# Pacing of the second batch's row sends from the Pool queue into the sorted buffer

A Trainium2 kernel in raw Bass, reviewed for correctness before it was run.

## The reference

~~~python
import numpy as np
import jax
import jax.numpy as jnp
def _softmax(x, axis=-1):
    return jax.nn.softmax(x, axis=axis)
def _gelu(x):
    return jax.nn.gelu(x, approximate=True)
def _silu(x):
    return jax.nn.silu(x)
def _sigmoid(x):
    return jax.nn.sigmoid(x)
def _layernorm(x, axis=-1, eps=1e-05):
    m = jnp.mean(x, axis=axis, keepdims=True)
    v = jnp.var(x, axis=axis, keepdims=True)
    return (x - m) / jnp.sqrt(v + eps)
def _scatter_add(tgt, idx, src, axis=0):
    return tgt.at[idx].add(src)
def _segment_sum(src, seg, n):
    return jax.ops.segment_sum(src, seg, n)
kernel_name = 'mk_seq_postln_d1_jaxref_r8_cdbf9e'
def setup_inputs(seed: int=0):
    np.random.seed(seed)
    _w = jnp.asarray
    def _L0_attn_setup():
        import jax, jax.numpy as jnp
        import numpy as np
        N_HEADS = 16
        HEAD_DIM = 64
        DIM = 128
        BATCH = 2
        SEQ = 256
        key = jax.random.key(seed)
        ks = jax.random.split(key, 6)
        hd = N_HEADS * HEAD_DIM
        scale_in = 1.0 / np.sqrt(DIM)
        scale_out = 1.0 / np.sqrt(hd)
        return {'x': jax.random.normal(ks[0], (BATCH, SEQ, DIM), dtype=jnp.float32), 'Wq': jax.random.normal(ks[1], (DIM, hd), dtype=jnp.float32) * scale_in, 'Wk': jax.random.normal(ks[2], (DIM, hd), dtype=jnp.float32) * scale_in, 'Wv': jax.random.normal(ks[3], (DIM, hd), dtype=jnp.float32) * scale_in, 'Wo': jax.random.normal(ks[4], (hd, DIM), dtype=jnp.float32) * scale_out, 'bo': jnp.zeros((DIM,), dtype=jnp.float32)}
    _L0_attn_in = _L0_attn_setup()
    def _L0_ffn_setup():
        import jax, jax.numpy as jnp
        import numpy as np
        TOP_K = 2
        key = jax.random.key(seed)
        k1, k2, k3, k4 = jax.random.split(key, 4)
        B, S, H, F, E = (2, 256, 128, 352, 8)
        hidden_states = jax.random.normal(k1, (B, S, H), dtype=jnp.float32)
        wqkv = jax.random.normal(k2, (3 * E, H), dtype=jnp.float32) * 0.02
        w1 = jax.random.normal(k3, (E, 2 * F, H), dtype=jnp.float32) * 0.02
        w2 = jax.random.normal(k4, (E, H, F), dtype=jnp.float32) * 0.02
        return {'hidden_states': hidden_states, 'wqkv': wqkv, 'w1': w1, 'w2': w2}
    _L0_ffn_in = _L0_ffn_setup()
    _d = {'L0_attn_x': _L0_attn_in['x'], 'L0_attn_Wq': _L0_attn_in['Wq'], 'L0_attn_Wk': _L0_attn_in['Wk'], 'L0_attn_Wv': _L0_attn_in['Wv'], 'L0_attn_Wo': _L0_attn_in['Wo'], 'L0_attn_bo': _L0_attn_in['bo'], 'L0_ffn_wqkv': _L0_ffn_in['wqkv'], 'L0_ffn_w1': _L0_ffn_in['w1'], 'L0_ffn_w2': _L0_ffn_in['w2']}
    _x0 = _d['L0_attn_x']
    _d['L0_attn_x'] = jax.random.normal(jax.random.fold_in(jax.random.key(seed), 1), (2, 1024, 128), dtype=_x0.dtype)
    del _x0
    return _d
def reference(L0_attn_x, L0_attn_Wq, L0_attn_Wk, L0_attn_Wv, L0_attn_Wo, L0_attn_bo, L0_ffn_wqkv, L0_ffn_w1, L0_ffn_w2):
    def _L0_attn_ref(x, Wq, Wk, Wv, Wo, bo):
        import jax, jax.numpy as jnp
        import numpy as np
        N_HEADS = 16
        HEAD_DIM = 64
        DIM = 128
        BATCH = 2
        SEQ = 256
        b, s, _ = x.shape
        q = (x @ Wq).reshape(b, s, N_HEADS, HEAD_DIM)
        k = (x @ Wk).reshape(b, s, N_HEADS, HEAD_DIM)
        v = (x @ Wv).reshape(b, s, N_HEADS, HEAD_DIM)
        dot = jnp.einsum('bihd,bkhd->bhik', q, k)
        w = jax.nn.softmax(dot / jnp.sqrt(jnp.float32(HEAD_DIM)), axis=-1)
        a = jnp.einsum('bhij,bjhd->bihd', w, v)
        a = a.reshape(b, s, N_HEADS * HEAD_DIM)
        return a @ Wo + bo
    def _L0_ffn_ref(hidden_states, wqkv, w1, w2):
        import jax, jax.numpy as jnp
        import numpy as np
        TOP_K = 2
        b, s, h = hidden_states.shape
        E = w1.shape[0]
        mixed = hidden_states @ wqkv.T
        q, k, v = jnp.split(mixed, 3, axis=-1)
        q = q.astype(jnp.float32)
        k = k.astype(jnp.float32)
        v = v.astype(jnp.float32)
        attn = jax.nn.softmax(q[..., :, None] * k[..., None, :], axis=-1)
        logits = jnp.einsum('bsej,bsj->bse', attn, v).reshape(-1, E)
        top_logits, idx = jax.lax.top_k(logits, TOP_K)
        scores = jax.nn.softmax(top_logits.astype(jnp.float32), axis=-1).astype(hidden_states.dtype)
        N = b * s
        x = hidden_states.reshape(N, h)
        token_ids = jnp.repeat(jnp.arange(N), TOP_K)
        expert_ids = idx.reshape(-1)
        x_rep = x[token_ids]
        out = jnp.zeros_like(x_rep)
        for e in range(E):
            h1 = x_rep @ w1[e].T
            a, g = jnp.split(h1, 2, axis=-1)
            he = jax.nn.silu(a) * g @ w2[e].T
            out = out + jnp.where((expert_ids == e)[:, None], he, jnp.zeros((), out.dtype))
        out = out * scores.reshape(-1, 1)
        combined = out.reshape(N, TOP_K, h).sum(axis=1)
        return combined.reshape(b, s, h)
    x = L0_attn_x
    x = _layernorm(x + _L0_attn_ref(x, L0_attn_Wq, L0_attn_Wk, L0_attn_Wv, L0_attn_Wo, L0_attn_bo), axis=-1)
    x = _layernorm(x + _L0_ffn_ref(x, L0_ffn_wqkv, L0_ffn_w1, L0_ffn_w2), axis=-1)
    return x
_drawn_inputs = setup_inputs
def setup_inputs(seed=0):
    import zlib
    import numpy as np
    out = dict(_drawn_inputs(seed))
    spreads = {'L0_attn_bo': (0.0, 0.1)}
    factors = {'L0_ffn_wqkv': 8.0, 'L0_ffn_w1': 8.0, 'L0_ffn_w2': 8.0}
    for name, (base, spread) in spreads.items():
        noise = np.random.default_rng([zlib.crc32(name.encode()), seed]).standard_normal(out[name].shape)
        drawn = base * np.exp(spread * noise) if base else spread * noise
        out[name] = jnp.asarray(drawn.astype(out[name].dtype))
    for name, factor in factors.items():
        out[name] = (out[name] * factor).astype(out[name].dtype)
    return out
~~~

## The kernel before

This version passed the check below.

Parts that the change does not touch are left out, as marked.

~~~python
from contextlib import ExitStack
import concourse.bass as bass
from concourse import mybir
ALU = mybir.AluOpType
ACT = mybir.ActivationFunctionType
AX = mybir.AxisListType
F32 = mybir.dt.float32
F32R = mybir.dt.float32r
F16 = mybir.dt.float16
I32 = mybir.dt.int32
P = 128
B, S, D = 2, 1024, 128
H, HD = 16, 64
E, F = 8, 352
T = B * S // P
TB = S // P
PAIRS = B * H // 2
VW = 2 * HD + 1
EPS = 1e-5
SCALE = HD ** -0.5
EXP_BIAS = 4.0
V_TOP = 32768.0
QK_TOP = 4096.0
XW_TOP = 16384.0
MAX_UNIT = 32768.0
QK_UNIT = QK_TOP / (D * XW_TOP * XW_TOP)
V_UNIT = V_TOP / (D * XW_TOP * XW_TOP)
CH = 8
PCH = 2 * CH
HALF = PAIRS // 2
LEAD_S = 3
LEAD_M = 14
PRO_MISC = 9
PRO_V = T
assert LEAD_M + 2 == PRO_V
JOBS = {0: ("values", 0), 1: ("maxima", 1), 2: ("project", 0), 4: ("project", 1), 6: ("project", 2), 8: ("project", 3),
        10: ("maxima", 0), 11: ("turn", 0), 12: ("add", 0), 13: ("turn", 1), 14: ("add", 1), 15: ("values", 1)}
FRONT_JOBS = {(9, 15): ("turnx", 0), (10, 9): ("turnx", 1), (10, 15): ("mix", 0), (11, 0): ("mix", 1), (13, 0): ("rank", 0)}
FRONT_WORK = (("vector", 9, 0, "statistics", 0), ("vector", 9, 0, "statistics", 1), ("vector", 9, 1, "statistics", 2),
# ... lines 40 to 55 left out
SEND_AT = {divmod(PCH * 14 + (8 * n) // 3, PCH): n for n in range(12)}
LATE_WORK = {0: (("values", 0),), 1: (("sums", 1), ("ratio", 0), ("best", 0), ("margin", 0)),
# ... lines 58 to 61 left out
LATE_RANK = 6
LATE_LOGITS = 3
LATE_SEND = 8
FRONT_SCALAR = {(11, 10): "products", (12, 5): "logits"}
PIECES = ((0, 3), (3, 6), (6, 8))
PAD = 4
NBB = T + E - 1
ROW = D + 2
NOWHERE = 1 << 20
F_CHUNKS = [(0, 128), (128, 128), (256, 96)]
# ... lines 72 to 98 left out
class Front:
    def __init__(self, nc, ctx, y, v):
        sb = lambda name, shape, dt: ctx.enter_context(nc.sbuf_tensor(name, shape, dt))
        sem = lambda name: ctx.enter_context(nc.semaphore(name))
# ... lines 103 to 143 left out
        self.s_part = [{"vector": sem("s_vector_part"), "pool": sem("s_pool_part"), "scalar": sem("s_scalar_part")},
                       {"vector": sem("s_late_part")}]
        self.s_sent = [sem("s_sent0"), sem("s_sent1")]
        self.steps = {"vector": 0, "pool": 0}
    def then(self, engine, name, ins):
# ... lines 149 to 166 left out
FRONT_CONSTANTS = 9
# ... lines 168 to 197 left out
HALF_ONE = 0x5F3759DF
REFINED = 3
# ... lines 200 to 350 left out
def send_row(nc, f, io, b, n):
    t, slot = divmod(n, 2)
    nc.gpsimd.indirect_dma_start(
        io["sorted"][:, :], bass.IndirectOffsetOnAxis(f.where_i[:, b, slot, t:t + 1], 0),
        f.rows[b][:, slot, t, :], None).then_inc(f.s_sent[b], 16)
def front_mix(nc, f, out, tiles):
    for i in tiles:
# ... lines 358 to 369 left out
def attention(nc, io, mem):
    f = mem["front"]
    with ExitStack() as ctx:
        sb = lambda name, shape, dt: ctx.enter_context(nc.sbuf_tensor(name, shape, dt))
        sem = lambda name: ctx.enter_context(nc.semaphore(name))
# ... lines 375 to 402 left out
        sps = ctx.enter_context(nc.psum_tensor("sps", [P, 2, 1024], F32))
        mps = ctx.enter_context(nc.psum_tensor("mps", [P, 1024], F32))
        pair_bank = ctx.enter_context(nc.psum_tensor("pair_bank", [P, 2, 512], F32))
        ops, misc = pair_bank[:, 0, :], pair_bank[:, 1, :]
        early_mps = [mps[:], pair_bank[:].rearrange("p n c -> p (n c)")]
        O = ops[:, 0:4 * (HD + 1)].rearrange("p (q c) -> p q c", c=HD + 1)
# ... lines 409 to 928 left out
def mixture(nc, io, mem):
    f = mem["front"]
    YB = 16
    FINAL = NBB + 8
    PARTS = 8 + REFINED
    with ExitStack() as ctx:
        sb = lambda name, shape, dt: ctx.enter_context(nc.sbuf_tensor(name, shape, dt))
        sem = lambda name: ctx.enter_context(nc.semaphore(name))
# ... lines 937 to 952 left out
        bank = ctx.enter_context(nc.psum_tensor("bank", [P, 8, 512], F32))
# ... lines 954 to 975 left out
        def _(sp):
# ... lines 977 to 981 left out
            def fetch_block(i):
                sp.dma_start(xb[:, i % NBB, :], io["sorted"][i * P:(i + 1) * P, :]).then_inc(s_xb[i % NBB], 16)
            def fetch_home(k):
                sp.dma_start(back[:, 4 * k:4 * k + 4], io["home"][4 * k * 2 * P:(4 * k + 4) * 2 * P, :].rearrange(
                    "(t p s) d -> p t s d", p=P, s=2)).then_inc(s_back[k], 16)
            out = io["out"].rearrange("b (t p) d -> p (b t) d", p=P)
            def store(k):
                sp.wait_ge(s_final, min(4 * k + 4, T - 2))
                if k == 3:
                    sp.wait_ge(s_final_dve, 1)
                sp.dma_start(out[:, 4 * k:4 * k + 4, :], y[:, 4 * k:4 * k + 4, :]).then_inc(s_out, 16)
            sp.wait_ge(f.s_sent[0], 16 * 2 * TB)
            for i in range(NBB):
                fetch_block(i)
            sp.wait_ge(f.s_sent[1], 16 * 2 * TB)
            for i in range(NBB, B * NBB):
                sp.wait_ge(s_gone[i - NBB], 16)
                fetch_block(i)
            fetch_home(0)
            fetch_home(1)
            store(0)
            store(1)
            for k in range(NBB):
                sp.wait_ge(s_gone[k], 32)
            fetch_home(2)
            fetch_home(3)
            store(2)
            store(3)
            sp.wait_ge(s_out, 16 * (T // 4))
        @block.tensor
        def _(pe):
            for half in range(2):
                for q in range(4):
                    tr = nc.tensor.transpose(bank[:, half, q * P:(q + 1) * P], mem["ao"][:, 1, 4 * half + q, :],
                                             mem["ident"][:])
                tr.then_inc(s_ao, 1)
            for half in range(2):
                pe.wait_ge(s_aoT, half + 1)
                for q in range(4):
                    mm = nc.tensor.matmul(bank[:, 3 + half, q * D:(q + 1) * D], aoT[:, half, q * P:(q + 1) * P],
                                          mem["wo"][:, 1, :], start=True, stop=True)
                mm.then_inc(s_wout, 1)
            for half in range(2):
                pe.wait_ge(s_normed[half], 1)
                for q in range(4):
                    tr = nc.tensor.transpose(tps[:, half, q * P:(q + 1) * P], y[:, TB + 4 * half + q, :], mem["ident"][:])
                tr.then_inc(s_turn, 1)
            pe.wait_ge(f.s_wg, 16)
            for half in range(2):
                pe.wait_ge(s_taken, half + 1)
                mm = front_mix(nc, f, mps, range(4 * half, 4 * half + 4))
            mm.then_inc(s_mixmm, 1)
            def turn_block(i):
                pe.wait_ge(s_xb[i % NBB], 16 * (i // NBB) + 16)
                if i >= 2:
                    pe.wait_ge(s_xlo, i - 1)
                nc.tensor.transpose(x_of(i), xb[:, i % NBB, 0:D], mem["ident"][:]).then_inc(s_xt, 1)
            def hidden(i, owner_of):
                pe.wait_ge(s_xlo, i + 1)
                if i >= 2:
                    pe.wait_ge(s_he, i - 1)
                for out, o in ((a_of(i), 0), (g_of(i), F)):
                    w_hi = w1_hi[:, bass.ds(owner_of, 1), o:o + F].rearrange("p e f -> p (e f)")
                    w_lo = w1_lo[:, bass.ds(owner_of, 1), o:o + F].rearrange("p e f -> p (e f)")
                    nc.tensor.matmul(out, x_hi[:, i % 2, :], w_hi, start=True, stop=False)
                    nc.tensor.matmul(out, x_hi[:, i % 2, :], w_lo, start=False, stop=False)
                    mm = nc.tensor.matmul(out, x_lo[:, i % 2, :], w_hi, start=False, stop=True)
                mm.then_inc(s_h, 1)
            def turn_hidden(i):
                pe.wait_ge(s_he, i + 1)
                if i >= 1:
                    pe.wait_ge(s_heT, i)
                for c, (off, n) in enumerate(F_CHUNKS):
                    tr = nc.tensor.transpose(heT_bank[0:n, c * P:(c + 1) * P], he[:, i % 2, off:off + n], mem["ident"][:])
                tr.then_inc(s_het, 1)
            def down(i, owner_of):
                if i >= 1:
                    pe.wait_ge(s_yb, i)
                if i == LATE_RANK:
                    f.wait_part(pe, 1, "count", 0)
                    front_rank(nc, f, rank_bank).then_inc(s_rank, 1)
                pe.wait_ge(s_heT, i + 1)
                if i == LATE_RANK:
                    pe.wait_ge(s_ranked, 1)
                for c, (off, n) in enumerate(F_CHUNKS):
                    w = w2[0:n, bass.ds(owner_of, 1), c, :].rearrange("p e d -> p (e d)")
                    mm = nc.tensor.matmul(y_bank, heT[0:n, i % 2, c * P:(c + 1) * P], w, start=(c == 0),
                                          stop=(c == len(F_CHUNKS) - 1))
                mm.then_inc(s_ymm, 1)
            f.wait_part(pe, 0, "owner", 1)
            pe.wait_ge(s_mixed, 1)
            turn_block(0)
            turn_block(1)
            pe.wait_ge(s_wlo, E)
            pe.wait_ge(s_w2, 16 * 2 * E)
            owners = {}
            for i in range(B * NBB + 2):
                if i == NBB:
                    f.wait_part(pe, 1, "owner", 1)
                if i < B * NBB:
                    owners[i] = pe.value_load(f.owner_i[0:1, i:i + 1], min_val=0, max_val=E - 1)
                    hidden(i, owners[i])
                if i + 2 < B * NBB:
                    turn_block(i + 2)
                if 1 <= i < B * NBB + 1:
                    turn_hidden(i - 1)
                if i >= 2:
                    down(i - 2, owners[i - 2])
        @block.scalar
        def _(act):
            def high_weights(e):
                nc.scalar.copy(w1_hi[:, e, :], w1[:, e, :]).then_inc(s_whi, 1)
            act.wait_ge(f.s_w1, 16 * E)
            high_weights(0)
            for half in range(2):
                act.wait_ge(s_ao, half + 1)
                nc.scalar.activation(aoT[:, half, :], bank[:, half, :], ACT.Copy,
                                     scale=mem["vinv"][:, 0:1]).then_inc(s_aoT, 1)
            for e in range(1, E):
                high_weights(e)
            act.wait_ge(s_spread, 1)
            nc.scalar.activation(f.rstd[:, TB:], f.mv[:, TB:, 1], ACT.Sqrt, bias=EPS).then_inc(s_root, 1)
            act.wait_ge(s_shifted, 1)
            for t in range(TB, TB + 4):
                ins = nc.scalar.activation(y[:, t, :], y[:, t, :], ACT.Identity, bias=f.shift[:, t:t + 1],
                                           scale=f.rstd[:, t:t + 1])
            ins.then_inc(s_normed[0], 1)
            for half in range(2):
                act.wait_ge(s_turn, half + 1)
                nc.scalar.copy(f.x1T[:, half * 512:(half + 1) * 512], tps[:, half, :]).then_inc(s_taken, 1)
            act.wait_ge(s_mixmm, 1)
            nc.scalar.copy(f.mixed[:].rearrange("p t c -> p (t c)"), mps).then_inc(s_mixed, 1)
            front_exp(nc, act, f, 1, "products")
            def take_block(i):
                act.wait_ge(s_xt, i + 1)
                if i >= 2:
                    act.wait_ge(s_h, i - 1)
                nc.scalar.copy(x_hi[:, i % 2, :], x_of(i)).then_inc(s_xhi, 1)
            def silus(i):
                act.wait_ge(s_h, i + 1)
                if i >= 2:
                    act.wait_ge(s_he, i - 1)
                nc.scalar.activation(silu[:, i % 2, :], a_of(i), ACT.Silu).then_inc(s_silu, 1)
            def take_hidden(i):
                act.wait_ge(s_het, i + 1)
                if i >= 2:
                    act.wait_ge(s_ymm, i - 1)
                nc.scalar.copy(heT[:, i % 2, 0:2 * P], heT_bank[:, 0:2 * P])
                nc.scalar.copy(heT[0:F - 2 * P, i % 2, 2 * P:], heT_bank[0:F - 2 * P, 2 * P:]).then_inc(s_heT, 1)
            def weigh(i):
                act.wait_ge(s_ymm, i + 1)
                if i >= YB:
                    act.wait_ge(s_gone[(i - YB) % NBB], 16 * ((i - YB) // NBB + 1))
                nc.scalar.activation(yb[:, i % YB, :], y_bank, ACT.Copy,
                                     scale=xb[:, i % NBB, D + 1:D + 2]).then_inc(s_yb, 1)
            def apply_norm(t):
                act.wait_ge(s_ready, 1)
                nc.scalar.activation(y[:, t, :], y[:, t, :], ACT.Identity, bias=f.shift[:, t:t + 1],
                                     scale=f.rstd[:, t:t + 1]).then_inc(s_final, 1)
            take_block(0)
            take_block(1)
            for i in range(B * NBB + 2):
                if i < B * NBB:
                    silus(i)
                if i + 2 < B * NBB:
                    take_block(i + 2)
                if 1 <= i < B * NBB + 1:
                    take_hidden(i - 1)
                if i >= 2:
                    weigh(i - 2)
                if i == LATE_LOGITS:
                    front_exp(nc, act, f, 1, "logits")
                if FINAL + PARTS <= i < FINAL + PARTS + TB // 2:
                    apply_norm(2 * (i - FINAL - PARTS))
                    apply_norm(2 * (i - FINAL - PARTS) + 1)
            for k in (2, 3):
                act.wait_ge(s_spread, k)
                nc.scalar.activation(f.rstd[:, 4 * k:4 * k + 4], f.mv[:, 4 * k:4 * k + 4, 1], ACT.Sqrt,
                                     bias=EPS).then_inc(s_root, 1)
            for k in (2, 3):
                act.wait_ge(s_shifted, k)
                for t in range(4 * k, 4 * k + (4 if k == 2 else 2)):
                    nc.scalar.activation(y[:, t, :], y[:, t, :], ACT.Identity, bias=f.shift[:, t:t + 1],
                                         scale=f.rstd[:, t:t + 1]).then_inc(s_final, 1)
        @block.gpsimd
        def _(pool):
            for n in range(len(SEND_AT), 2 * TB):
                send_row(nc, f, io, 0, n)
            row_ids(nc, f, 1, s_ids)
            for slot in range(2):
                for half in range(2):
                    pool.wait_ge(s_normed[half], 1)
                    nc.gpsimd.tensor_copy(f.rows[1][:, slot, 4 * half:4 * half + 4, 0:D],
                                          y[:, TB + 4 * half:TB + 4 * half + 4, :]).then_inc(s_rows1, 1)
            def send_rows():
                pool.wait_ge(s_ids, 2)
                pool.wait_ge(s_rows1, 4)
                f.wait_part(pool, 1, "weight", 0)
                f.wait_part(pool, 1, "where", 1)
                for n in range(2 * TB):
                    send_row(nc, f, io, 1, n)
            for i in range(B * NBB):
                if i == LATE_SEND:
                    send_rows()
                pool.wait_ge(s_yb, i + 1)
                nc.gpsimd.indirect_dma_start(
                    io["home"][:, :], bass.IndirectOffsetOnAxis(xb[:, i % NBB, D:D + 1].bitcast(I32), 0),
                    yb[:, i % YB, :], None, bounds_check=2 * T * P - 1, oob_is_err=False).then_inc(s_gone[i % NBB], 16)
        @block.vector
        def _(dve):
            def add_output(half):
                tiles = slice(TB + 4 * half, TB + 4 * half + 4)
                dve.wait_ge(s_wout, half + 1)
                f.then(dve, "vector", nc.vector.tensor_tensor(y[:, tiles, :], bank[:, 3 + half, :].rearrange(
                    "p (q d) -> p q d", q=4), y[:, tiles, :], ALU.add))
            def low_weights(e):
                dve.wait_ge(s_whi, e + 1)
                nc.vector.tensor_tensor(w1_lo[:, e, :], w1[:, e, :], w1_hi[:, e, :], ALU.subtract).then_inc(s_wlo, 1)
            then = lambda ins: f.then(dve, "vector", ins)
            part = lambda kind, k=0: front_part(nc, dve, "vector", f, 1, kind, k)
            def factors(tiles, n):
                dve.wait_ge(s_root, n)
                then(nc.vector.reciprocal(f.rstd[:, tiles], f.rstd[:, tiles]))
                then(nc.vector.scalar_tensor_tensor(out=f.shift[:, tiles], in0=f.mv[:, tiles, 0], scalar=-1.0,
                                                    in1=f.rstd[:, tiles], op0=ALU.mult, op1=ALU.mult))
            def apply_here(tiles):
                for t in tiles:
                    ins = nc.vector.tensor_scalar(y[:, t, :], y[:, t, :], f.rstd[:, t:t + 1], f.shift[:, t:t + 1],
                                                  ALU.mult, ALU.add)
                return ins
            low_weights(0)
            add_output(0)
            then(statistics_of(nc, f, range(TB, TB + 4)))
            add_output(1)
            then(statistics_of(nc, f, range(TB + 4, T)))
            spread_of(nc, f, range(TB, T)).then_inc(s_spread, 1)
            low_weights(1)
            factors(slice(TB, T), 1)
            nc.vector.tensor_copy(f.square[:, 0:1], f.shift[:, TB:TB + 1]).then_inc(s_shifted, 1)
            apply_here(range(TB + 4, T)).then_inc(s_normed[1], 1)
            for e in range(2, E):
                low_weights(e)
            dve.wait_ge(s_mixed, 1)
            part("multiply")
            part("top")
            part("subtract")
            def take_ranks():
                dve.wait_ge(s_rank, 1)
                nc.vector.tensor_copy(f.ranked[:], rank_bank).then_inc(s_ranked, 1)
                dve.wait_ge(s_ranked, 1)
            def split_block(i):
                dve.wait_ge(s_xhi, i + 1)
                nc.vector.tensor_tensor(x_lo[:, i % 2, :], x_of(i), x_hi[:, i % 2, :], ALU.subtract).then_inc(s_xlo, 1)
            def gated(i):
                dve.wait_ge(s_silu, i + 1)
                if i >= 2:
                    dve.wait_ge(s_het, i - 1)
                nc.vector.tensor_tensor(he[:, i % 2, :], silu[:, i % 2, :], g_of(i), ALU.mult).then_inc(s_he, 1)
            def final_part(b, step):
                if step < 4:
                    k, slot = 2 * b + step // 2, step % 2
                    group = slice(4 * k, 4 * k + 4)
                    dve.wait_ge(s_back[k], 16)
                    f.then(dve, "vector", nc.vector.tensor_tensor(y[:, group, :], y[:, group, :], back[:, group, slot, :], ALU.add))
                if step in (4, 5):
                    k = 2 * b + step - 4
                    then(statistics_of(nc, f, range(4 * k, 4 * k + 4)))
                if step == 6:
                    then(spread_of(nc, f, range(b * TB, (b + 1) * TB)))
                if step >= 7:
                    if step == 7:
                        then(nc.vector.tensor_scalar(f.mv[:, b * TB:(b + 1) * TB, 1], f.mv[:, b * TB:(b + 1) * TB, 1],
                                                     EPS, None, ALU.add))
                        then(halve_of(nc, f, slice(b * TB, (b + 1) * TB)))
                    then(root_of(nc, nc.vector, then, f, slice(b * TB, (b + 1) * TB), step - 7))
                if step == PARTS - 1:
                    shift_of(nc, nc.vector, then, f, slice(b * TB, (b + 1) * TB)).then_inc(s_ready, 1)
            split_block(0)
            split_block(1)
            part("sums", 0)
            part("invert")
            for i in range(B * NBB):
                gated(i)
                if i + 2 < B * NBB:
                    split_block(i + 2)
                for kind, k in LATE_WORK.get(i, ()):
                    if (kind, k) == ("over", 0):
                        take_ranks()
                    part(kind, k)
                if FINAL <= i < FINAL + PARTS:
                    final_part(0, i - FINAL)
            for k in (2, 3):
                final_part(1, 2 * (k - 2))
                final_part(1, 2 * (k - 2) + 1)
                final_part(1, 2 + k)
                spread_of(nc, f, range(4 * k, 4 * k + 4)).then_inc(s_spread, 1)
                if k == 3:
                    factors(slice(8, 12), 2)
                    nc.vector.tensor_copy(f.square[:, 0:1], f.shift[:, 8:9]).then_inc(s_shifted, 1)
            factors(slice(12, 16), 3)
            nc.vector.tensor_copy(f.square[:, 0:1], f.shift[:, 12:13]).then_inc(s_shifted, 1)
            apply_here((14, 15)).then_inc(s_final_dve, 1)
def bass_transformer_layer_moe(nc, x, xT, Wq, Wk, Wv, Wo, bo, wqkvT, w1T, w2T, out):
    io = dict(x=x, xT=xT, Wq=Wq, Wk=Wk, Wv=Wv, Wo=Wo, bo=bo, wqkvT=wqkvT, w1T=w1T, w2T=w2T, out=out)
    io["sorted"] = nc.dram_tensor("sorted", [B * NBB * P, ROW], F32, kind="Internal").ap()
    io["home"] = nc.dram_tensor("home", [2 * T * P, D], F32, kind="Internal").ap()
    with ExitStack() as ctx:
        sb = lambda name, shape, dt: ctx.enter_context(nc.sbuf_tensor(name, shape, dt))
        mem = {
            "pad": sb("pad", [P, ROW], F32),
            "s_padded": ctx.enter_context(nc.semaphore("s_padded")),
            "ident": sb("ident", [P, P], F32),
            "y": sb("y", [P, T, D], F32),
            "ao": sb("ao", [P, 2, TB, P], F32),
            "wo": sb("wo", [P, 2, D], F32),
            "vinv": sb("vinv", [P, 1], F32),
            "flat": sb("v", [P, T * H * VW], F16),
            "s_ids": ctx.enter_context(nc.semaphore("s_ids")),
        }
        mem["v"] = mem["flat"][:].rearrange("p (t h c) -> p t h c", t=T, h=H)
        mem["front"] = Front(nc, ctx, mem["y"], mem["flat"])
        attention(nc, io, mem)
        mixture(nc, io, mem)
def kernel(L0_attn_x, L0_attn_Wq, L0_attn_Wk, L0_attn_Wv, L0_attn_Wo, L0_attn_bo, L0_ffn_wqkv, L0_ffn_w1, L0_ffn_w2):
    import numpy as np
    import concourse.bacc as bacc
    from concourse.bass_utils import run_bass_kernel_spmd
    x = np.ascontiguousarray(L0_attn_x)
    ins = {
        "x": x,
        "xT": np.ascontiguousarray(x.reshape(B * S, D).T),
        "Wq": L0_attn_Wq, "Wk": L0_attn_Wk, "Wv": L0_attn_Wv, "Wo": L0_attn_Wo, "bo": L0_attn_bo,
        "wqkvT": np.ascontiguousarray(np.asarray(L0_ffn_wqkv).T),
        "w1T": np.ascontiguousarray(np.asarray(L0_ffn_w1).transpose(0, 2, 1)),
        "w2T": np.ascontiguousarray(np.asarray(L0_ffn_w2).transpose(0, 2, 1)),
    }
    nc = bacc.Bacc("TRN2", target_bir_lowering=False, num_devices=1)
    arrays, args = {}, []
    for name, a in ins.items():
        a = np.ascontiguousarray(a)
        arrays[f"in_{name}"] = a
        args.append(nc.dram_tensor(f"in_{name}", a.shape, mybir.dt.from_np(a.dtype), kind="ExternalInput").ap())
    args.append(nc.dram_tensor("out_0", (B, S, D), F32, kind="ExternalOutput").ap())
    bass_transformer_layer_moe(nc, *args)
    r = run_bass_kernel_spmd(nc, [arrays], core_ids=[0])
    return r.results[0]["out_0"]
~~~

## The change

The second batch's sixteen indirect DMAs, which scatter token rows into `sorted`, used to be issued back to back from GpSimd. The change paces them, so that from the third send on the queue first waits on the batch's send semaphore and only about two sends are outstanding at a time. The home scatters that share the Pool queue should then meet fewer queued descriptors. The rows sent, their destinations and the total count that SP waits for stay the same.

~~~diff
--- before.py
+++ after.py
@@ -1178,8 +1178,10 @@
                 pool.wait_ge(s_rows1, 4)
                 f.wait_part(pool, 1, "weight", 0)
                 f.wait_part(pool, 1, "where", 1)
                 for n in range(2 * TB):
+                    if n >= 2:
+                        pool.wait_ge(f.s_sent[1], 16 * (n - 1))
                     send_row(nc, f, io, 1, n)
             for i in range(B * NBB):
                 if i == LATE_SEND:
                     send_rows()
~~~

## The check

The check is the build for the chip, then a run in the instruction-level simulator with its race detector on. The run must end, and the outputs must be finite and agree with the reference within bounds. The ways it can end:

A. it passes
B. a data race: two accesses to the same memory (SBUF, PSUM or DRAM) that nothing orders, a PSUM bank conflict among them
C. a semaphore race: a wait that different increments can meet, or an increment or clear that is not ordered with a wait and can change what the wait sees
D. deadlock or hang: instructions wait on each other for ever, whether the build finds the cycle, the simulator stops, or the run times out
E. NaN or inf turns up in an output or on the way
F. wrong values: finite, but they differ from the reference by more than the check allows
G. a read of memory that was never written or still holds another tile's data, or an access out of bounds
H. the build refuses the kernel: no space, an operand or instruction that the hardware rules do not allow, or a check of the builder such as low-precision accumulation
I. the chip stops the program with an error

## The review, before the run

**Scope.** Only `send_rows()` in the Pool block changes. With `TB` = 8 the loop runs n = 0..15. Each trip issues one indirect DMA that adds 16 to `f.s_sent[1]`. From n = 2 a trip first runs `pool.wait_ge(f.s_sent[1], 16 * (n - 1))`.

**Counts and deadlock.** At trip n, sends 0..n-1 have been issued, so the semaphore can reach 16n, and the wait asks for 16(n-1). At n = 2 that is 16 of 32; at n = 15 it is 224 of 240. Every wait can be met by DMAs already issued, which need nothing further from Pool. The final total is still 256, which is what `sp.wait_ge(f.s_sent[1], 16 * 2 * TB)` expects. In the visible code only `send_row` with b = 1 raises this semaphore; the sends of batch 0 use `s_sent[0]`. The pause delays home scatters and so `s_gone`. `weigh` needs those only from i = 16 (`YB`), and the pause ends by itself. No cycle.

**Data.** Each send reads its own slice of `f.rows[1]` and its own column of `where_i`, guarded by `s_ids`, `s_rows1` and the two `wait_part` calls, all unchanged. The sends go to the same rows of `sorted` as before. SP reads the second half of `sorted` only after all 256 increments, when every send has landed. The new waits protect no buffer, so values, shapes, finiteness and initialisation are as in the passing version.

**What the new wait means (least trust).** It names an intermediate value of a semaphore shared by two DMAs in flight. At n = 2, sends 0 and 1 are both outstanding and the wait asks for 16. Send 0 alone can supply that, or send 1 alone, or 8 engine completions from each. Nothing orders the two, since both were issued without a wait between them.

Being on one Pool queue does not help. The Trainium skill's DMA: Bandwidth & Descriptors page says that the engines serving a DMA finish independently. It warns that a threshold on a semaphore shared by two in-flight DMAs can be passed on the later one's increments.

The pattern repeats on all 14 waits. At n = 3, value 32 is wanted from three issued sends. The wait at n = 2 did not establish that send 0 was done, so sends 0, 1 and 2 may all still be contributing. The wait therefore does not even identify which send has finished.

**Comparison with the rest of the kernel.** Every other visible DMA wait avoids this. `s_xb[i % NBB]` and `s_gone[i % NBB]` are one semaphore per slot, and the second use of a slot is issued only after the first has been consumed: `sp.wait_ge(s_gone[i - NBB], 16)` precedes the refetch. `s_back[k]` is one per group. `s_out`, `s_w2`, `f.s_w1` and both existing `s_sent` waits ask for the full total. Partial counts on `s_final`, `s_h` and `s_yb` are fed by one compute engine in order. The changed loop alone waits for a partial sum of unordered DMA increments.

**Could it still pass?** It passes if the detector treats DMAs of one queue as completing in order, or ignores waits that guard no memory. The result would then be right. A detector that checks which increments can satisfy a wait should stop at the first such wait, n = 2. Two alternating semaphores, each waited to its full count before reuse, would give the same pacing cleanly.

**Other checks.** There is no new PSUM or SBUF access, so no bank conflict or space problem. A wait on Pool for a semaphore raised by its own DMAs builds.

Chances: A 14%, B 2%, C 79%, D 2%, E 0.5%, F 0.5%, G 0.5%, H 1%, I 0.5%.

Forecast: C.

## The result

The version failed with a semaphore race.

~~~text
SemaphoreRace: Pool (I-17295) waits for semaphore $113 s_sent1 >= 16, which can be met by Pool (I-17289) (incremented it to 16) and also by Pool (I-17292) (incremented it to 32): on hardware the wait may pass after either.
~~~

## The repair

A later version passed the same check. Against the failing version:

~~~diff
--- before.py
+++ after.py
@@ -137,19 +137,19 @@
         self.where_i = sb("where_i", [P, B, 2, TB], I32)
         self.passed = sb("passed", [1, NBB, E], F32)
         self.owner = sb("owner", [1, NBB], F32)
         self.owner_i = sb("owner_i", [1, B * NBB], I32)
         self.rows = [sb("rows0", [P, 2, TB, ROW], F32)]
         self.s_wg, self.s_w1, self.s_const, self.s_gexp = sem("s_wg"), sem("s_w1"), sem("s_const"), sem("s_gexp")
         self.s_chain = {"vector": sem("s_vector_chain"), "pool": sem("s_pool_chain")}
         self.s_part = [{"vector": sem("s_vector_part"), "pool": sem("s_pool_part"), "scalar": sem("s_scalar_part")},
                        {"vector": sem("s_late_part")}]
-        self.s_sent = [sem("s_sent0"), sem("s_sent1")]
+        self.s_sent = [sem("s_sent0"), sem("s_sent1_even"), sem("s_sent1_odd")]
         self.steps = {"vector": 0, "pool": 0}
     def then(self, engine, name, ins):
         self.steps[name] += 1
         ins.then_inc(self.s_chain[name], 1)
         engine.wait_ge(self.s_chain[name], self.steps[name])
     def number(self, kind, k):
         return [work[3:] for work in FRONT_WORK].index((kind, k))
     def parts_before(self, b, name, number):
         if b == 1:
@@ -346,19 +346,19 @@
     last.then_inc(f.s_part[b][name], 1)
 def front_at(nc, engine, name, f, pp, s):
     for on, pair, step, kind, k in FRONT_WORK:
         if (on, pair, step) == (name, pp, s):
             front_part(nc, engine, name, f, 0, kind, k)
 def send_row(nc, f, io, b, n):
     t, slot = divmod(n, 2)
     nc.gpsimd.indirect_dma_start(
         io["sorted"][:, :], bass.IndirectOffsetOnAxis(f.where_i[:, b, slot, t:t + 1], 0),
-        f.rows[b][:, slot, t, :], None).then_inc(f.s_sent[b], 16)
+        f.rows[b][:, slot, t, :], None).then_inc(f.s_sent[b and 1 + n % 2], 16)
 def front_mix(nc, f, out, tiles):
     for i in tiles:
         mm = nc.tensor.matmul(out[:, i * 3 * E:(i + 1) * 3 * E], f.x1T[:, i * P:(i + 1) * P], f.wg[:], start=True, stop=True)
     return mm
 def front_rank(nc, f, out):
     nc.tensor.matmul(out[:, 0:TB * E], f.before[:], f.chosen[:, PAD:, :].rearrange("p t e -> p (t e)"),
                      start=True, stop=False)
     nc.tensor.matmul(out[:, 0:TB * E], f.ones[:], f.cum[:, 0, PAD - 1:PAD + TB - 1, :].rearrange("p t e -> p (t e)"),
                      start=False, stop=True)
@@ -987,19 +987,20 @@
             out = io["out"].rearrange("b (t p) d -> p (b t) d", p=P)
             def store(k):
                 sp.wait_ge(s_final, min(4 * k + 4, T - 2))
                 if k == 3:
                     sp.wait_ge(s_final_dve, 1)
                 sp.dma_start(out[:, 4 * k:4 * k + 4, :], y[:, 4 * k:4 * k + 4, :]).then_inc(s_out, 16)
             sp.wait_ge(f.s_sent[0], 16 * 2 * TB)
             for i in range(NBB):
                 fetch_block(i)
-            sp.wait_ge(f.s_sent[1], 16 * 2 * TB)
+            sp.wait_ge(f.s_sent[1], 16 * TB)
+            sp.wait_ge(f.s_sent[2], 16 * TB)
             for i in range(NBB, B * NBB):
                 sp.wait_ge(s_gone[i - NBB], 16)
                 fetch_block(i)
             fetch_home(0)
             fetch_home(1)
             store(0)
             store(1)
             for k in range(NBB):
                 sp.wait_ge(s_gone[k], 32)
@@ -1174,19 +1175,19 @@
                     nc.gpsimd.tensor_copy(f.rows[1][:, slot, 4 * half:4 * half + 4, 0:D],
                                           y[:, TB + 4 * half:TB + 4 * half + 4, :]).then_inc(s_rows1, 1)
             def send_rows():
                 pool.wait_ge(s_ids, 2)
                 pool.wait_ge(s_rows1, 4)
                 f.wait_part(pool, 1, "weight", 0)
                 f.wait_part(pool, 1, "where", 1)
                 for n in range(2 * TB):
                     if n >= 2:
-                        pool.wait_ge(f.s_sent[1], 16 * (n - 1))
+                        pool.wait_ge(f.s_sent[1 + n % 2], 16 * (n // 2))
                     send_row(nc, f, io, 1, n)
             for i in range(B * NBB):
                 if i == LATE_SEND:
                     send_rows()
                 pool.wait_ge(s_yb, i + 1)
                 nc.gpsimd.indirect_dma_start(
                     io["home"][:, :], bass.IndirectOffsetOnAxis(xb[:, i % NBB, D:D + 1].bitcast(I32), 0),
                     yb[:, i % YB, :], None, bounds_check=2 * T * P - 1, oob_is_err=False).then_inc(s_gone[i % NBB], 16)
         @block.vector
~~~

## Which parts matter

Each of these was run through the same check:

- only the part of the repair at lines 146 to 146 (from `self.s_sent = [sem("s_sent0"), sem("s_sent1")]`) of the failing version: failed with a semaphore race ("SemaphoreRace: Pool (I-17295) waits for semaphore $113 s_sent1_even >= 16, which can be met by Pool (I-17289) (incremented it to 16) and also by Pool (I-17292) (incremented it to 32): on hardware the wait may pass after either.")
- only the part of the repair at lines 355 to 355 (from `f.rows[b][:, slot, t, :], None).then_inc(f.s_sent[b], 16)`) of the failing version: was refused by the build ("IndexError: list index out of range /   line 1166, in mixture: @block.gpsimd /   line 1187, in _: send_rows()")
- only the part of the repair at lines 996 to 996 (from `sp.wait_ge(f.s_sent[1], 16 * 2 * TB)`) of the failing version: was refused by the build ("IndexError: list index out of range /   line 1328, in kernel: bass_transformer_layer_moe(nc, *args) /   line 1307, in bass_transformer_layer_moe: mixture(nc, io, mem)")
- only the part of the repair at lines 1183 to 1183 (from `pool.wait_ge(f.s_sent[1], 16 * (n - 1))`) of the failing version: was refused by the build ("IndexError: list index out of range /   line 1306, in bass_transformer_layer_moe: mixture(nc, io, mem) /   line 1166, in mixture: @block.gpsimd")
- the repair without its part at lines 146 to 146 (from `self.s_sent = [sem("s_sent0"), sem("s_sent1")]`) of the failing version: was refused by the build ("IndexError: list index out of range /   line 1328, in kernel: bass_transformer_layer_moe(nc, *args) /   line 1307, in bass_transformer_layer_moe: mixture(nc, io, mem)")
- the repair without its part at lines 355 to 355 (from `f.rows[b][:, slot, t, :], None).then_inc(f.s_sent[b], 16)`) of the failing version: failed with a semaphore race ("SemaphoreRace: Pool (I-17296) waits for semaphore $113 s_sent1_even >= 16, which can be met by Pool (I-17290) (incremented it to 16) and also by Pool (I-17293) (incremented it to 32): on hardware the wait may pass after either.")

## Why

**The fault.** Two lines meet. `send_row` ends with `.then_inc(f.s_sent[b], 16)`, so all sixteen sends of batch 1 raise one semaphore, `s_sent1`. The added line `pool.wait_ge(f.s_sent[1], 16 * (n - 1))` then asks for a partial total of it while more sends than that total are already issued.

**How the message arises.**
- Trips n = 0 and n = 1 issue a send each, with no wait between them. In the tool's account the first brings `s_sent1` to 16 and the second to 32.
- Trip n = 2 waits for 16 * (2 - 1) = 16. Only this trip asks for 16 on this semaphore, so I-17295 is its wait, and I-17289 and I-17292 are the sends of trips 0 and 1.
- Nothing orders those two sends, so either can be the one that meets the wait.

The tool reports this as "can be met by Pool (I-17289) … and also by Pool (I-17292)". Every later trip has the same shape: it asks for 16(n - 1) with 16n issued. Only the first such wait was reported.

No data access depends on this wait. Each send reads its own slice of `f.rows[1]`. SP reads the second half of `sorted` only after 256, the full total.

**The repair.** It gives even and odd sends their own semaphores. At trip n the wait is `16 * (n // 2)` on the semaphore of n's parity.
- At n = 2 the even semaphore has had only send 0 issued on it, so it can reach 16 and no more.
- At n = 4 sends 0 and 2 are issued on it, and the wait asks for 32.
- At n = 15 the seven odd sends 1 to 13 are issued, and the wait asks for 112.

Each wait is now for everything issued so far on its semaphore, so it means that send n - 2 has finished. This cures the ambiguity and does not merely hide it: at most two sends are outstanding, and it is known which. SP's single wait for 256 becomes two waits for 8 * 16 = 128, because each parity has eight sends.

**What the part runs show.**
- Line 146 alone leaves all sends on one semaphore, and the same race returns under the name `s_sent1_even`.
- Lines 355, 996 or 1183 alone, and the repair without line 146, index a third semaphore that does not exist, and the build refuses them.
- The repair without line 355 still puts all sends on `s_sent[1]`, and the race returns at 16.

The cure is therefore the split of the increments at line 355, for which line 146 supplies the semaphore. Lines 996 and 1183 adjust the waits to the split.

Leaving out 996 or 1183 alone was not run. By the counts, 996 left as it was would ask for 256 of a possible 128. Line 1183 left as it was would at n = 4 ask the even semaphore for 48 with 32 issued. Both should hang.

A smaller way out is to delete the two added lines, which gives back the version that passed the check, without pacing.

**Not settled.** No run shows whether the pacing gains any time, or whether the tool would have reported further waits.

## On a chip

The ambiguity is real on a chip: the Trainium skill's page DMA: Bandwidth & Descriptors says the engines of a DMA finish independently, and that with two DMAs in flight on one semaphore a threshold can be passed by the later one's increments. By the code shown, no wrong data should follow, since the wait guards no buffer and SP still waits for the full 256; what is lost is the pacing guarantee, because one lagging engine could have many sends queued while the others fill the count. No run on a chip is shown.

## The review in hindsight

The review was right, in cause, letter and place. The deciding step was to read the threshold against what had been issued by then: "At n = 2, sends 0 and 1 are both outstanding and the wait asks for 16." It then noted that either send could supply that and that being on one Pool queue does not help. The tool names exactly that wait and those two increments.

Two further steps helped. It closed deadlock by counting (224 of 240 at n = 15), so a reachable threshold was not mistaken for an unambiguous one. It also compared the loop with the kernel's other visible DMA semaphores, which are kept per slot or group or waited to their full total.

Its suggestion of "Two alternating semaphores, each waited to its full count before reuse" is the repair that passed. It also said that the waits protect no buffer and that values would stay right, which agrees with the code. No real flaw stands out.

## What to carry to other kernels

When a change adds a wait on a DMA semaphore, compare the threshold with everything that can have been issued on that semaphore by then. If that is more than the wait asks for and nothing else orders those DMAs, several of them can meet it, even when they come from one queue and the wait guards no data. For a window of two in flight, use two semaphores in turn and wait for each one's full issued total before the next DMA on it, then change every other wait on the old semaphore to the new totals.
